# A change to a kernel

A Trainium2 kernel in raw Bass. Each change is traced through the code before it is run; then its result is given, and at the end why.

## The inputs

From the reference program:

~~~python
kernel_name = 'mk_gps_d1_gnn_r16_8e442d'
~~~

The reference program's inputs, by name, type and shape:

~~~text
x: float32 [3125, 256]
src: int32 [50000]
dst: int32 [50000]
edge_type_3: int32 [50000]
L0_gnn_conv_w: float32 [3, 3, 256, 256]
L0_gnn_gru_wih: float32 [3, 768, 256]
L0_gnn_gru_whh: float32 [3, 768, 256]
L0_gnn_gru_bih: float32 [3, 768]
L0_gnn_gru_bhh: float32 [3, 768]
L0_gnn_ln_gamma: float32 [256]
L0_gnn_ln_beta: float32 [256]
L0_mix_Wqkv: float32 [768, 256]
L0_mix_bqkv: float32 [768]
L0_mix_Wproj: float32 [256, 256]
L0_mix_bproj: float32 [256]
L0_mix_temperature: float32 [1, 8, 1, 1]
L0_ffn_Wg: float32 [256, 8]
L0_ffn_bg: float32 [8]
L0_ffn_W1: float32 [8, 256, 1024]
L0_ffn_b1: float32 [8, 1024]
L0_ffn_W2: float32 [8, 1024, 256]
L0_ffn_b2: float32 [8, 256]
~~~

## The kernel

This version passes the check below. Parts that the changes do not touch are left out, as marked.

~~~python
import concourse.bass as bass
from concourse import mybir
from contextlib import ExitStack
F32 = mybir.dt.float32
F16 = mybir.dt.float16
BF16 = mybir.dt.bfloat16
I16 = mybir.dt.int16
I32 = mybir.dt.int32
ALU = mybir.AluOpType
ACT = mybir.ActivationFunctionType
AX = mybir.AxisListType
N, C, E = 3125, 256, 50000
STEPS, TYPES = 3, 3
P = 128
KC = C // P
PT = 112
TILES = 28
NP = PT * TILES
GW = 4 * PT
GROUPS = NP // GW
LAST = N - PT * (TILES - 1)
# ... lines 22 to 39 left out
HEADS, HD = 8, 32
ND = HD // 2 + 1
FEAT = ND * HD + HD + 1
FCH = (FEAT + P - 1) // P
FP = FCH * P
VD = HD + 1
SC = float(HD) ** 0.25
# ... lines 47 to 50 left out
def counted(eng, sem, base):
    count = [0]
    def step(ins):
        count[0] += 1
        ins.then_inc(sem, 1)
        eng.wait_ge(sem, base + count[0])
        return count[0]
    return step
def scoped(nc, ctx):
    mine = []
    def sem(name):
        mine.append(nc.alloc_semaphore(name))
        return mine[-1]
# ... lines 64 to 68 left out
def gps_layer_kernel(nc, A):
    def sb(name, shape, dt=F32):
        return nc.alloc_sbuf_tensor(name, shape, dt)
    sem = nc.alloc_semaphore
# ... lines 73 to 77 left out
    sums = nc.dram_tensor("h_sums", [NP, C], F32).ap()
# ... lines 79 to 82 left out
    ident = sb("ident", [P, P])
    ones = sb("ones", [1, 512])
# ... lines 85 to 94 left out
    with nc.Block() as block:
        @block.gpsimd
        def _(e):
            e.memset(ident[:, :], 0.0).then_inc(s_z, 1)
            e.wait_ge(s_z, 1)
            e.affine_select(out=ident[:, :], in_=ident[:, :], compare_op=ALU.not_equal, fill=1.0,
                            base=0, pattern=[[-1, P]], channel_multiplier=1).then_inc(s_c, 1)
            e.memset(ones[:, :], 1.0).then_inc(s_c, 1)
            e.iota(iota_d[:, :], [[1, DT]], base=0, channel_multiplier=0).then_inc(s_c, 1)
        @block.vector
        def _(e):
            e.wait_ge(s_c, 3)
            for t in range(TYPES):
                e.tensor_scalar(iota_keys[:, t * DT:(t + 1) * DT], iota_d[:, :], TYPEKEY * t, None, ALU.add).then_inc(cdve, 1)
            e.wait_ge(cdve, 3)
    edge_tables(nc, A, ones, keys, bases, idx0, idx1, tab)
    with nc.sbuf_tensor("acc_mix", [PT, TILES, C], F32) as acc:
        with nc.sbuf_tensor("xnT", [P, KC, NP], F32) as xnT:
# ... lines 113 to 116 left out
    with nc.sbuf_tensor("acc", [PT, TILES, C], F32) as acc:
        gnn_out(nc, A, acc, acc_rows, sums)
        ffn(nc, A, acc, ident, ones, slots_in, slots_out, out)
def edge_tables(nc, A, ones, keys, bases, idx0, idx1, tab):
    with ExitStack() as ctx:
        sem = scoped(nc, ctx)
        def sb(name, shape, dt=F32):
            return ctx.enter_context(nc.sbuf_tensor(name, shape, dt))
        def ps(name, shape):
            return ctx.enter_context(nc.psum_tensor(name, shape, F32))
# ... lines 127 to 133 left out
        low, high, span = (sb(f"e_{n}", [1, NB]) for n in ("low", "high", "span"))
# ... lines 135 to 143 left out
        with nc.Block() as block:
# ... lines 145 to 155 left out
            def _(e):
                e.memset(anti[:, :], 0.0).then_inc(e_io, 1)
                e.wait_ge(e_io, 1)
                e.affine_select(out=anti[:, :], in_=anti[:, :], compare_op=ALU.not_equal, fill=1.0,
                                base=1 - P, pattern=[[1, P]], channel_multiplier=1).then_inc(e_io, 1)
# ... lines 161 to 223 left out
def normalise(nc, tag, acc, xnT, ident, load=None, rows=None, cols=None, keep=None):
    with ExitStack() as ctx:
        sem = scoped(nc, ctx)
# ... lines 227 to 231 left out
        xr = ctx.enter_context(nc.sbuf_tensor(f"{tag}_xr", [PT, 2, C], F32))
        pt = [ctx.enter_context(nc.psum_tensor(f"{tag}_pt{i}", [P, KC, 256], F32)) for i in range(2)]
        n_z, n_in, n_d, n_v, n_s, n_x, n_t, n_c, n_o, n_g, n_l, n_b = (sem(f"norm_{tag}_{n}") for n in (
            "zeroed", "loaded", "dve", "var", "std", "rows", "turned", "copied", "stored", "high", "low", "stats"))
        with nc.Block() as block:
            @block.vector
            def _(e):
# ... lines 239 to 241 left out
                with e.Fori(0, TILES) as i:
                    e.bn_stats(stats[:, bass.ds(i, 1), :].rearrange("p a c -> p (a c)"), acc[:, bass.ds(i, 1), :].rearrange("p a c -> p (a c)")).then_inc(n_b, 1)
# ... lines 244 to 249 left out
                e.sem_inc(n_v, 1)
                e.wait_ge(n_s, 1)
                step(e.reciprocal(rstd[:, :], std[:, :]))
                with e.Fori(0, TILES // 2) as pair:
                    i = pair * 2
                    for b in range(2):
# ... lines 256 to 258 left out
                        e.tensor_scalar(xr[:, b, :], acc[:, bass.ds(i + b, 1), :].rearrange("p a c -> p (a c)"),
                                        mv[:, bass.ds(i + b, 1), 0], rstd[:, bass.ds(i + b, 1)],
                                        ALU.subtract, ALU.mult).then_inc(n_x, 1)
                        if rows is not None:
                            e.wait_ge(n_g, i + b + 1)
                            e.tensor_tensor(gm[:, bass.ds(i + b, 1), C:2 * C].rearrange("p a c -> p (a c)"), xr[:, b, :],
                                            gm[:, bass.ds(i + b, 1), 0:C].rearrange("p a c -> p (a c)"), ALU.subtract).then_inc(n_l, 1)
            @block.scalar
            def _(e):
                e.wait_ge(n_v, 1)
                e.activation(std[:, :], rstd[:, :], ACT.Sqrt).then_inc(n_s, 1)
                if keep is not None:
                    e.sem_inc(n_g, 2)
                with e.Fori(0, TILES // 2) as pair:
                    i = pair * 2
                    for b in range(2):
                        e.wait_ge(n_x, i + b + 1)
                        if rows is not None:
                            e.activation(gm[:, bass.ds(i + b, 1), 0:C].rearrange("p a c -> p (a c)"), xr[:, b, :], ACT.Copy).then_inc(n_g, 1)
                        if keep is not None:
                            e.activation(keep[:, bass.ds(i + b, 1), :].rearrange("p a c -> p (a c)"), xr[:, b, :], ACT.Copy).then_inc(n_g, 1)
                        e.wait_ge(n_t, i + b + 3)
                        e.activation(xnT[:, :, bass.ds((i + b) * PT, PT)], pt[b][:, :, 0:PT], ACT.Copy).then_inc(n_c, 1)
            @block.tensor
            def _(e):
                e.sem_inc(n_c, 2)
                e.sem_inc(n_t, 2)
                with e.Fori(0, TILES // 2) as pair:
                    i = pair * 2
                    for b in range(2):
                        e.wait_ge(n_x, i + b + 1)
                        e.wait_ge(n_c, i + b + 1)
                        for k in range(KC):
                            last = e.transpose(pt[b][:, k, 0:PT], xr[:, b, k * P:(k + 1) * P], ident[0:PT, 0:PT])
                        last.then_inc(n_t, 1)
            @block.sync
            def _(e):
                if load is not None:
                    n = PT * (TILES - 1)
                    e.dma_start(acc[:, 0:TILES - 1, :], load[0:n, :].rearrange("(i p) c -> p i c", p=PT)).then_inc(n_in, 16)
                    e.wait_ge(n_z, 1)
                    e.dma_start(acc[0:LAST, TILES - 1, :], load[n:N, :]).then_inc(n_in, 16)
                    e.wait_ge(n_l, TILES)
                    e.dma_start(rows.rearrange("(i p) c -> p i c", p=PT), gm[:, :, :]).then_inc(n_o, 16)
                    e.wait_ge(n_c, TILES + 2)
                    e.dma_start(cols, xnT[:, :, :]).then_inc(n_o, 16)
                    e.wait_ge(n_o, 32)
def mix(nc, A, acc, xnT, ident, ones):
    with ExitStack() as ctx:
        m_parts = ctx.enter_context(nc.sbuf_tensor("moments", [P, HEADS * FCH, 3, VD], BF16))
        qT = [ctx.enter_context(nc.sbuf_tensor(f"q_cols{i}", [P, KC, NP], F16)) for i in range(2)]
        mix_moments(nc, A, xnT, ident, ones, m_parts, qT)
        yo = ctx.enter_context(nc.sbuf_tensor("mix_y", [PT, TILES, C], F32))
        mix_queries(nc, ident, m_parts, qT, yo)
        mix_project(nc, A, acc, ident, ones, yo)
def mix_moments(nc, A, xnT, ident, ones, m_parts, qT):
    with ExitStack() as ctx:
        sem = scoped(nc, ctx)
        def sb(name, shape, dt=F32):
# ... lines 318 to 509 stand in the diff
                step(e.tensor_tensor(M[:, :, :], M[:, :, :], m_parts[:, :, 0, :], ALU.subtract))
                step(e.tensor_copy(m_parts[:, :, 1, :], M[:, :, :]))
                step(e.tensor_tensor(m_parts[:, :, 2, :], M[:, :, :], m_parts[:, :, 1, :], ALU.subtract))
def mix_queries(nc, ident, m_parts, qT, yo):
    with ExitStack() as ctx:
        sem = scoped(nc, ctx)
        def sb(name, shape, dt=F32):
            return ctx.enter_context(nc.sbuf_tensor(f"mq_{name}", shape, dt))
        def ps(name, shape):
            return ctx.enter_context(nc.psum_tensor(f"mq_{name}", shape, F32))
        HPC = P // HD
        wrap = sb("wrap", [P, HPC, HD + HD // 2])
        sel = sb("sel", [P, HPC, FP], F16)
        rep = sb("rep", [P, HPC, P], F16)
        ones_row = sb("ones_row", [1, GW], F16)
        one_rows = sb("one_rows", [1, P], F16)
        a = [sb(f"a{b}", [P, GW]) for b in range(2)]
        F = [sb(f"F{c}", [P, GW]) for c in range(FCH)]
        zero = sb("zero", [1, P], F16)
        zero_y = sb("zero_y", [1, 4 * 3 * VD], F16)
        Fh = [[sb(f"Fh{b}{c}", [P, GW], F16) for c in range(FCH)] for b in range(2)]
        Fl = [[sb(f"Fl{b}{c}", [P, GW], F16) for c in range(FCH)] for b in range(2)]
        yr = sb("yr", [PT, 4, 1])
        ysum = sb("ysum", [PT, 4, VD])
        pa = ps("pa", [P, GW])
        pb = [ps(f"pb{c}", [P, GW]) for c in range(FCH)]
        py = [ps(f"py{b}", [PT, 4, 3, VD]) for b in range(2)]
        S = {n: sem(f"mq_{n}") for n in ("set", "ready", "a", "a_out", "b", "feat", "f_hi", "f_lo", "f_lo_pool", "y", "recip", "y_out")}
        TURNS = GROUPS * HEADS
        ON_POOL = (0, 1, 3)
        ON_DVE = [c for c in range(FCH) if c not in ON_POOL]
        def rows(c):
            return 2 * HD if c == FCH - 1 else P
        def turns(body, lead):
            def run(e):
                if lead:
                    lead(e, 0, 0)
                with e.Fori(0, TURNS // 2 - 1) as p:
                    for b in range(2):
                        body(e, p * 2 + b, b, True)
                body(e, TURNS - 2, 0, True)
                body(e, TURNS - 1, 1, False)
            return run
        with nc.Block() as block:
            @block.vector
            def _(e):
                step = counted(e, S["set"], 0)
                for hh in range(HPC):
                    step(e.tensor_copy(wrap[:, hh, 0:HD], ident[:, hh * HD:(hh + 1) * HD]))
                    step(e.tensor_copy(wrap[:, hh, HD:HD + HD // 2], ident[:, hh * HD:hh * HD + HD // 2]))
                step(e.memset(sel[:, :, :], 0.0))
                w4 = wrap[:, :, :].ap
                win = bass.AP(wrap[:, :, :].tensor, wrap[:, :, :].offset, [list(w4[0]), [HD + HD // 2, HPC], [1, ND], [1, HD]])
# ... lines 563 to 574 left out
                e.sem_inc(S["ready"], 1)
                e.sem_inc(S["f_lo"], len(ON_DVE))
                e.sem_inc(S["feat"], FCH + 1)
                e.sem_inc(S["y_out"], 2)
                def low(e, w, b, c):
                    e.wait_ge(S["f_hi"], w * FCH + c + 1 + FCH)
                    e.wait_ge(S["y"], w + 1)
                    e.tensor_tensor(Fl[b][c][0:rows(c), :], F[c][0:rows(c), :], Fh[b][c][0:rows(c), :], ALU.subtract).then_inc(S["f_lo"], 1)
                def features(e, w, b):
                    e.wait_ge(S["a_out"], w + 2)
                    for c in range(FCH):
                        u = w * FCH + c
                        e.wait_ge(S["b"], u + 1)
                        e.wait_ge(S["f_hi"], u + 1)
                        if c in ON_POOL:
                            e.wait_ge(S["f_lo_pool"], w * len(ON_POOL) + ON_POOL.index(c) + 1)
                        else:
                            e.wait_ge(S["f_lo"], w * len(ON_DVE) + ON_DVE.index(c) + 1)
                        e.tensor_tensor(F[c][0:rows(c), :], a[b][0:rows(c), :], pb[c][0:rows(c), :], ALU.mult).then_inc(S["feat"], 1)
# ... lines 594 to 611 left out
            def _(e):
                e.sem_inc(S["a_out"], 1)
                e.sem_inc(S["f_hi"], FCH)
                def high(e, w, b):
# ... lines 616 to 622 left out
                def body(e, w, b, more):
                    if more:
                        high(e, w + 1, 1 - b)
                turns(body, high)(e)
            @block.gpsimd
            def _(e):
                e.sem_inc(S["f_lo_pool"], len(ON_POOL))
                def low(e, w, b):
                    for c in ON_POOL:
                        e.wait_ge(S["f_hi"], w * FCH + c + 1 + FCH)
                        e.wait_ge(S["y"], w + 1)
                        e.tensor_tensor(Fl[b][c][0:rows(c), :], F[c][0:rows(c), :], Fh[b][c][0:rows(c), :], ALU.subtract).then_inc(S["f_lo_pool"], 1)
                def body(e, w, b, more):
                    if more:
                        low(e, w + 1, 1 - b)
                turns(body, low)(e)
            @block.tensor
            def _(e):
# ... lines 641 to 645 left out
                def factor(e, w, bank, s, o, last_chunk):
                    g, h = w // HEADS, w % HEADS
                    for i in range(2):
                        mm = e.matmul(bank[:, :], s[:, bass.ds(h % HPC, 1), o:o + P].rearrange("p a c -> p (a c)"),
                                      qT[i][:, bass.ds(h // HPC, 1), bass.ds(g * GW, GW)].rearrange("p a c -> p (a c)"),
                                      start=(i == 0), stop=(i == 1 and not last_chunk))
                    if last_chunk:
                        mm = e.matmul(bank[:, :], one_rows[:, :], ones_row[:, :], start=False, stop=True)
# ... lines 654 to 657 left out
                def multiply(e, w, b, c):
# ... lines 659 to 667 left out
                    for t in range(4):
                        for f, parts in ((Fh, 3), (Fl, 2)):
                            mm = e.matmul(py[b][:, t, 0:parts, :].rearrange("p i e -> p (i e)"), f[b][c][:, t * PT:(t + 1) * PT],
# ... lines 671 to 677 left out
                def body(e, w, b, more):
                    if more:
                        vector(e, w + 1, 1 - b)
                    for c in range(FCH):
                        if more:
                            rotated(e, w + 1, 1 - b, c)
                        mm = multiply(e, w, b, c)
                    mm.then_inc(S["y"], 1)
                turns(body, lead)(e)
def mix_project(nc, A, acc, ident, ones, yo):
    with ExitStack() as ctx:
        sem = scoped(nc, ctx)
        def sb(name, shape, dt=F32):
            return ctx.enter_context(nc.sbuf_tensor(f"mp_{name}", shape, dt))
        def ps(name, shape):
            return ctx.enter_context(nc.psum_tensor(f"mp_{name}", shape, F32))
# ... lines 694 to 699 left out
        S = {n: sem(f"mp_{n}") for n in ("in", "ys", "turned", "yT", "sum", "added")}
        PAIRS = TILES // 2
        def tiles(body):
            def run(e):
                with e.Fori(0, PAIRS - 1) as p:
                    for b in range(2):
                        body(e, p * 2 + b, b, True)
                body(e, TILES - 2, 0, True)
                body(e, TILES - 1, 1, False)
            return run
        with nc.Block() as block:
            @block.sync
            def _(e):
                e.dma_start(wp[:, :, :], A["WprojT"].rearrange("(k p) n -> p k n", p=P)).then_inc(S["in"], 16)
                e.dma_start(bp[:, :], A["L0_mix_bproj"].rearrange("(a n) -> a n", a=1)).then_inc(S["in"], 16)
            @block.scalar
            def _(e):
# ... lines 717 to 719 left out
                def body(e, i, b, more):
                    if more:
                        turn(e, i + 1, 1 - b)
                    e.wait_ge(S["turned"], i + 3)
                    e.wait_ge(S["sum"], i + 1)
                    e.activation(yT[b][:, :, :], pt[b][:, :, :], ACT.Copy).then_inc(S["yT"], 1)
# ... lines 726 to 728 left out
            def _(e):
                e.sem_inc(S["turned"], 2)
                e.sem_inc(S["sum"], 2)
                e.wait_ge(S["in"], 32)
                def turn(e, i, b):
                    e.wait_ge(S["ys"], i + 1)
                    e.wait_ge(S["yT"], i + 1)
                    for k in range(KC):
                        mm = e.transpose(pt[b][:, k, :], ys[b][:, k * P:(k + 1) * P], ident[0:PT, 0:PT])
                    mm.then_inc(S["turned"], 1)
                def body(e, i, b, more):
# ... lines 740 to 749 left out
            def _(e):
                e.sem_inc(S["yT"], 2)
                e.sem_inc(S["added"], 2)
                def body(e, i, b, more):
                    e.wait_ge(S["sum"], i + 3)
                    r = acc[:, bass.ds(i, 1), :].rearrange("p a c -> p (a c)")
                    e.tensor_tensor(r, r, po[b][:, :], ALU.add).then_inc(S["added"], 1)
                tiles(body)(e)
def gnn_weights(nc, A, products, acc, acc_rows):
    with ExitStack() as ctx:
        sem = scoped(nc, ctx)
        wm = ctx.enter_context(nc.sbuf_tensor("gw_wm", [P, TYPES, STEPS, KC, C], F32))
        wi = ctx.enter_context(nc.sbuf_tensor("gw_wi", [P, TYPES, KC, 3 * C], F32))
# ... lines 763 to 810 left out
        def sb(name, shape, dt=F32):
            return ctx.enter_context(nc.sbuf_tensor(f"g_{name}", shape, dt))
# ... lines 813 to 831 left out
        sem = scoped(nc, ctx)
        def sb(name, shape, dt=F32):
            return ctx.enter_context(nc.sbuf_tensor(f"g{s}_{name}", shape, dt))
        def ps(name, shape):
            return ctx.enter_context(nc.psum_tensor(f"g{s}_{name}", shape, F32))
        names = ("w_in", "b_in", "set", "onehot", "batch", "added", "tables", "paced", "cleared", "ended", "pr", "pz", "pi", "ph", "r", "z", "t1", "t2", "n", "d",
                 "dz", "hnew", "turn", "rows_hi", "rows_lo", "hsum", "row_store", "col_store", "base_in")
        S = {n: sem(f"g{s}_{n}") for n in names}
# ... lines 840 to 844 left out
        base = sb("base", [P, KC, GW]) if last_step else None
# ... lines 846 to 1077 left out
                    e.tensor_tensor(brz[:, :, :], bi[:, :, :], bh[:, :, :], ALU.add).then_inc(S["set"], 1)
                else:
                    e.sem_inc(S["set"], 1)
# ... lines 1081 to 1109 left out
        sem = scoped(nc, ctx)
        def sb(name, shape, dt=F32):
            return ctx.enter_context(nc.sbuf_tensor(f"go_{name}", shape, dt))
        gm = sb("sums", [PT, TILES, C])
# ... lines 1114 to 1124 left out
            def _(e):
                e.dma_start(gm[:, :, :], sums.rearrange("(i p) c -> p i c", p=PT)).then_inc(o_gm, 16)
                e.dma_start(gam[:, :], A["L0_gnn_ln_gamma"].rearrange("(a c) -> a c", a=1).to_broadcast([PT, C])).then_inc(o_in, 16)
                e.dma_start(bet[:, :], A["L0_gnn_ln_beta"].rearrange("(a c) -> a c", a=1).to_broadcast([PT, C])).then_inc(o_in, 16)
                e.dma_start(acc[:, :, :], acc_rows.rearrange("(i p) c -> p i c", p=PT)).then_inc(o_acc, 16)
            @block.scalar
            def _(e):
                e.wait_ge(o_v, 1)
                e.activation(std[:, :], rstd[:, :], ACT.Sqrt).then_inc(o_s, 1)
# ... lines 1134 to 1174 left out
        sem = scoped(nc, ctx)
        def sb(name, shape, dt=F32):
            return ctx.enter_context(nc.sbuf_tensor(f"fg_{name}", shape, dt))
        wg, bg = sb("wg", [P, KC, XPT]), sb("bg", [1, XPT])
        none = sb("none", [P, C])
        xs = [sb(f"xs{b}", [P, KC, PT]) for b in range(2)]
# ... lines 1181 to 1201 left out
            def _(e):
                e.iota(io_i[:, :], [[1, XPT]], base=0, channel_multiplier=0).then_inc(f_io, 1)
# ... lines 1204 to 1249 left out
        sem = scoped(nc, ctx)
        def sb(name, shape, dt=F32):
            return ctx.enter_context(nc.sbuf_tensor(f"fr_{name}", shape, dt))
        io_i, io = sb("io_i", [PT, XPT], I32), sb("io", [PT, XPT])
        before = sb("before", [PT, PT])
        column = sb("column", [PT, 1])
# ... lines 1256 to 1258 left out
        run = sb("run", [1, TILES + 1, XPT])
        count_i, count = sb("count_i", [1, XPT], I32), sb("count", [1, XPT])
        start = sb("start", [1, XPT + 1])
        base = sb("base", [1, XPT])
        offset = sb("offset", [1, TILES, XPT])
# ... lines 1264 to 1313 left out
            def _(e):
                e.wait_ge(r_taken, 1)
                flat = taken[:, :, :].rearrange("p t x -> p (t x)")
                e.matmul(pc[:, :], column[:, :], flat, start=True, stop=True).then_inc(r_count, 1)
                e.matmul(pr[:, :], before[:, :], flat, start=True, stop=False)
                e.wait_ge(r_off, 1)
                e.matmul(pr[:, :], ones[0:1, 0:PT], offset[:, :, :].rearrange("p t x -> p (t x)"), start=False, stop=True).then_inc(r_rank, 1)
def ffn_turn(nc, ident, slots_in, slotsT):
    with ExitStack() as ctx:
        sem = scoped(nc, ctx)
# ... lines 1324 to 1328 left out
        turned, copied = sem("ft_turned"), sem("ft_copied")
# ... lines 1330 to 1332 left out
            def _(e):
                with e.Fori(0, LOADS // 2) as pair:
                    for b in range(2):
                        n = pair * 2 + b
                        e.wait_ge(turned, n * H + H)
                        e.dma_start(xr[b][:, :, :], slots_in[bass.ds(n * PART * P, PART * P), :].rearrange("(a p) c -> p a c", p=P)).then_inc(loaded[b], 16)
# ... lines 1339 to 1353 left out
            def _(e):
                with e.Fori(0, LOADS) as n:
                    for q in range(H):
                        e.wait_ge(turned, n * H + q + 1 + 2 * H)
                        e.activation(slotsT[:, :, bass.ds(n * (PART * P) + q * 2 * P, 2 * P)], pt[q % 2][:, :, :], ACT.Copy).then_inc(copied, 1)
def ffn_experts(nc, A, slotsT, first_tile, slots_out):
    with ExitStack() as ctx:
        sem = scoped(nc, ctx)
        def sb(name, shape, dt=F32):
            return ctx.enter_context(nc.sbuf_tensor(f"f_{name}", shape, dt))
# ... lines 1364 to 1373 left out
        x_b, x_p1, x_h, x_p2, x_y, x_done = (sem(f"ffn_{n}") for n in ("bias", "hidden_sum", "hidden", "expert_sum", "rows", "expert_done"))
        NFT = SLOTS // ST
        def tiles(e, x):
            t0 = e.value_load(first_tile[0:1, x:x + 1], min_val=0, max_val=NFT - 1)
            t1 = e.value_load(first_tile[0:1, x + 1:x + 2], min_val=1, max_val=NFT)
            return e.Fori(t0, t1)
# ... lines 1380 to 1444 left out
        sem = scoped(nc, ctx)
# ... lines 1446 to 1451 left out
            def _(e):
                for n in range(2 * TILES):
                    if n >= RING:
                        e.wait_ge(used, n - RING + 1)
                    e.indirect_dma_start(y[n % RING][:, :], None, slots_out, bass.IndirectOffsetOnAxis(ap=pos[:, n % 2, n // 2:n // 2 + 1], axis=0)).then_inc(landed[n % RING], 16)
# ... lines 1457 to 1492 left out
    arrays, A = {}, {}
# ... lines 1494 to 1496 left out
        A[name] = nc.dram_tensor(f"in_{name}", a.shape, _mybir.dt.from_np(a.dtype), kind="ExternalInput").ap()
# ... lines 1498 to 1501 left out
~~~

## The check

Each version is built for the chip and then run in the instruction-level simulator with its race detector on. The run must end, and the outputs must be finite and agree with the reference within bounds. A version can fail by a data race, a semaphore race, a deadlock, NaN or inf, wrong values, a read of memory that it has not written, or a refusal by the build. The simulator fills memory that was never written with NaN and refuses most reads of bytes that still belong to an earlier tile. The race detector takes semaphore waits and drains, with what follows from them, as order. Queue order serves between TensorE's matmuls and transposes, except in the row-tile case below; on another engine it does not order a compute instruction's write after an earlier compute instruction's read, whatever the distance. It also counts as data races, when nothing orders them, two engines on one PSUM bank and 32-partition quadrant, reads included; two matmuls from different row tiles of one tiling mode into one bank and quadrant; and two Pool instructions in which different Q7 cores both read or both write the same 16 partitions, the cores being counted from each operand's start partition. A wait on an engine's compute instruction covers its earlier compute instructions. Most reads of SBUF or PSUM bytes last written under another tensor's name are refused, padding included.

## Change 1, to the kernel above

~~~diff
--- before.py
+++ after.py
@@ -318,192 +318,274 @@
             return ctx.enter_context(nc.sbuf_tensor(f"mk_{name}", shape, dt))
         def ps(name, shape):
             return ctx.enter_context(nc.psum_tensor(f"mk_{name}", shape, F32))
+        NF = ND * HD + HD
+        NW = NF + 1
+        HH = HEADS // 2
         w = sb("w", [P, KC, 3 * C])
-        wb = sb("wb", [1, 3 * C])
+        bq = sb("bq", [P, KC])
+        bkv = sb("bkv", [3, 2 * C])
+        part = [sb(f"part{i}", [3, 2 * C], BF16) for i in range(3)]
+        left = sb("left", [3, 2 * C])
+        three = sb("three", [3, 2 * C])
+        bias3 = sb("bias3", [3, 2 * C], BF16)
+        ones3 = sb("ones3", [3, PT], BF16)
+        block_sum = sb("block_sum", [P, P // HD])
+        block_ones = sb("block_ones", [P, P // HD, HD])
         temp = sb("temp", [P, HEADS])
         tsq = sb("tsq", [P, HEADS])
         factor = sb("factor", [P, HEADS, FCH])
         M = sb("M", [P, HEADS * FCH, VD])
-        mask = sb("mask", [PT, TILES])
-        xs = [sb(f"xs{b}", [P, KC, PT]) for b in range(2)]
-        sq = sb("sq", [PT, 2 * C])
-        ss = sb("ss", [PT, 3, 2 * HEADS])
-        one = sb("one", [PT, HEADS])
-        ext = sb("ext", [PT, HEADS, HD + HD // 2])
-        qn = sb("qn", [PT, C])
-        F = sb("F", [PT, HEADS, ND * HD + HD])
-        Fh, Fl = ([sb(f"F{n}{b}", [PT, HEADS, FP], F16) for b in range(2)] for n in "hl")
-        vf, vr = sb("vf", [PT, HEADS, VD]), sb("vr", [PT, HEADS, VD])
-        v = [[sb(f"v{b}{i}", [PT, HEADS, VD], BF16) for i in range(3)] for b in range(2)]
-        zero = sb("zero", [P, 15 * VD])
-        pqk = [ps(f"pqk{b}", [PT, 2 * C]) for b in range(2)]
-        pv = [ps(f"pv{b}", [PT, C]) for b in range(2)]
-        pm = [ps(f"pm{i}", [P, 15 * VD]) for i in range(3)]
-        pqt = ps("pqt", [P, KC, PT])
-        S = {n: sem(f"mk_{n}") for n in ("in", "set", "vset", "dve", "pool", "xs", "proj", "pfree", "sq", "ss", "sqrt", "qn", "qt",
-                                         "q_hi", "q_lo", "feat", "f_hi", "f_lo", "f_lo_pool", "vf", "v_parts", "mm", "out")}
-        NF = ND * HD + HD
-        H2 = HEADS // 2
-        PAIRS = TILES // 2
-        def tiles(body):
-            def run(e):
-                with e.Fori(0, PAIRS - 1) as p:
-                    for b in range(2):
-                        body(e, p * 2 + b, b, True)
-                body(e, TILES - 2, 0, True)
-                body(e, TILES - 1, 1, False)
-            return run
-        def ext_window():
-            a = ext[:, :, :].ap
-            return bass.AP(ext[:, :, :].tensor, ext[:, :, :].offset, [list(a[0]), [HD + HD // 2, HEADS], [1, ND], [1, HD]])
+        mask = sb("mask", [PT, 1])
+        one = sb("one", [PT, HEADS, 1])
+        qc = [sb(f"qc{b}", [P, GW]) for b in range(2)]
+        qs = [sb(f"qs{b}", [P, GW]) for b in range(2)]
+        qr = [sb(f"qr{b}", [P, GW]) for b in range(2)]
+        qn = [sb(f"qn{b}", [P, GW]) for b in range(2)]
+        sq = [sb(f"sq{b}", [PT, C]) for b in range(2)]
+        ss = [sb(f"ss{b}", [PT, 3, HEADS]) for b in range(2)]
+        ext = [sb(f"ext{b}", [PT, HEADS, HD + HD // 2]) for b in range(2)]
+        F = [sb(f"F{b}", [PT, HEADS, NW]) for b in range(2)]
+        vf = [sb(f"vf{b}", [PT, HEADS, VD]) for b in range(2)]
+        sums = sb("sums", [P, 5 * 512])
+        pm = [ps(f"pm{i}", [P, 512]) for i in range(5)]
+        pkv = [ps(f"pkv{b}", [PT, 2 * C]) for b in range(2)]
+        S = {n: sem(f"mk_{n}") for n in ("in", "zero", "mask", "set", "biased", "q_sum", "q_out", "q_norm", "q_root", "q_dve", "q_new", "q_hi", "q_lo",
+                                         "kv", "sq", "v", "ss", "root", "small", "ext", "wrap", "linear", "feat", "mm", "sums", "turned", "out")}
+        QT = GROUPS * KC
+        def column(h, f):
+            return (h // 2) * NW + f
+        def pieces(h):
+            a, b = column(h, 0), column(h, NW)
+            cut = (a // 512 + 1) * 512
+            return ((a, cut), (cut, b))
         with nc.Block() as block:
             @block.sync
             def _(e):
                 e.dma_start(w[:, :, :], A["WqkvT"].rearrange("(k p) n -> p k n", p=P)).then_inc(S["in"], 16)
-                e.dma_start(wb[:, :], A["L0_mix_bqkv"].rearrange("(a n) -> a n", a=1)).then_inc(S["in"], 16)
+                e.dma_start(bq[:, :], A["L0_mix_bqkv"][0:C].rearrange("(k p) -> p k", p=P)).then_inc(S["in"], 16)
+                e.dma_start(bkv[:, :], A["L0_mix_bqkv"][C:3 * C].rearrange("(a n) -> a n", a=1).to_broadcast([3, 2 * C])).then_inc(S["in"], 16)
                 e.dma_start(temp[:, :], A["L0_mix_temperature"].rearrange("a h b c -> (a b c) h").to_broadcast([P, HEADS])).then_inc(S["in"], 16)
             @block.gpsimd
             def _(e):
-                e.memset(mask[:, :], 1.0 / N).then_inc(S["set"], 1)
+                e.memset(mask[:, :], 1.0 / N).then_inc(S["zero"], 1)
+                e.wait_ge(S["zero"], 1)
+                e.affine_select(out=mask[:, :], in_=mask[:, :], compare_op=ALU.is_ge, fill=0.0, base=LAST - 1,
+                                pattern=[[0, 1]], channel_multiplier=-1).then_inc(S["mask"], 1)
+            @block.tensor
+            def _(e):
+                def project(i):
+                    if i >= 2:
+                        e.wait_ge(S["sq"], i - 1)
+                        e.wait_ge(S["v"], i - 1)
+                        e.wait_ge(S["ext"], i - 1)
+                    for k in range(KC):
+                        e.matmul(pkv[i % 2][:, :], xnT[:, k, i * PT:(i + 1) * PT], w[:, k, C:3 * C], start=(k == 0), stop=False)
+                    e.matmul(pkv[i % 2][:, :], ones3[:, :], bias3[:, :], start=False, stop=True).then_inc(S["kv"], 1)
+                def query(n):
+                    g, m = n // KC, n % KC
+                    if n >= 2:
+                        e.wait_ge(S["q_out"], 2 * (n - 1))
+                    for k in range(KC):
+                        mm = e.matmul(pm[n % 2][:, 0:GW], w[:, k, m * P:(m + 1) * P], xnT[:, k, g * GW:(g + 1) * GW], start=(k == 0), stop=(k == KC - 1))
+                    mm.then_inc(S["q_sum"], 1)
+                def norm(n):
+                    e.wait_ge(S["q_out"], 2 * (n + 1))
+                    if n >= 2:
+                        e.wait_ge(S["q_root"], n - 1)
+                    e.matmul(pm[2 + n % 2][:, 0:GW], block_ones[:, :, :].rearrange("p a b -> p (a b)"), qs[n % 2][:, :], start=True, stop=True).then_inc(S["q_norm"], 1)
+                e.wait_ge(S["in"], 16 * 4)
                 e.wait_ge(S["set"], 1)
-                m = mask[:, TILES - 1:TILES]
-                e.affine_select(out=m, in_=m, compare_op=ALU.is_ge, fill=0.0, base=LAST - 1,
-                                pattern=[[0, 1]], channel_multiplier=-1).then_inc(S["set"], 1)
-                e.sem_inc(S["v_parts"], 1)
-                e.wait_ge(S["vset"], 1)
-                none = zero[0:PT, 0:HEADS * VD].rearrange("p (h e) -> p h e", h=HEADS)
-                e.sem_inc(S["f_lo_pool"], 1)
-                def body(e, i, b, more):
-                    n = 3 * i
-                    e.wait_ge(S["vf"], i + 1)
-                    e.wait_ge(S["mm"], i + 1)
-                    e.tensor_tensor(v[b][0][:, :, :], vf[:, :, :], none, ALU.subtract).then_inc(S["pool"], 1)
-                    e.wait_ge(S["pool"], n + 1)
-                    e.tensor_tensor(vr[:, :, :], vf[:, :, :], v[b][0][:, :, :], ALU.subtract).then_inc(S["pool"], 1)
-                    e.wait_ge(S["pool"], n + 2)
-                    e.tensor_tensor(v[b][1][:, :, :], vr[:, :, :], none, ALU.subtract).then_inc(S["pool"], 1)
-                    e.wait_ge(S["pool"], n + 3)
-                    e.tensor_tensor(v[b][2][:, :, :], vr[:, :, :], v[b][1][:, :, :], ALU.subtract).then_inc(S["v_parts"], 1)
-                    e.wait_ge(S["f_hi"], 2 * i + 2)
-                    e.tensor_tensor(Fl[b][:, H2:HEADS, 0:NF], F[:, H2:HEADS, :], Fh[b][:, H2:HEADS, 0:NF], ALU.subtract).then_inc(S["f_lo_pool"], 1)
-                tiles(body)(e)
+                for n in range(QT):
+                    query(n)
+                    if n:
+                        norm(n - 1)
+                norm(QT - 1)
+                e.wait_ge(S["biased"], 1)
+                project(0)
+                project(1)
+                e.wait_ge(S["q_root"], QT)
+                for i in range(TILES):
+                    e.wait_ge(S["v"], i + 1)
+                    e.wait_ge(S["linear"], i + 1)
+                    e.wait_ge(S["feat"], i + 1)
+                    for h in range(0, HEADS, 2):
+                        for half in range(2):
+                            for d in range(2):
+                                a, b = pieces(h + d)[half]
+                                f = a - column(h + d, 0)
+                                mm = e.matmul(pm[a // 512][64 * d:64 * d + VD, a % 512:a % 512 + b - a], vf[i % 2][:, h + d, :], F[i % 2][:, h + d, f:f + b - a],
+                                              start=(i == 0 and a % 512 == 0), stop=(i == TILES - 1), skip_group_check=True)
+                    mm.then_inc(S["mm"], 1)
+                    if i + 2 < TILES:
+                        project(i + 2)
+                e.wait_ge(S["sums"], 10)
+                for m in range(3):
+                    for j in range(min(15, HEADS * FCH - 15 * m)):
+                        h, c = (15 * m + j) // FCH, (15 * m + j) % FCH
+                        r = 64 * (h % 2)
+                        o = column(h, c * P)
+                        mm = e.matmul(pm[m][:, j * VD:(j + 1) * VD], sums[r:r + VD, o:o + P], ident[r:r + VD, r:r + VD], start=(j == 0), stop=True, skip_group_check=True)
+                    mm.then_inc(S["turned"], 1)
             @block.scalar
             def _(e):
-                def load_x(e, i, b):
-                    e.wait_ge(S["proj"], i + 1)
-                    e.activation(xs[b][:, :, :], xnT[:, :, bass.ds(i * PT, PT)], ACT.Copy).then_inc(S["xs"], 1)
-                def body(e, i, b, more):
-                    e.wait_ge(S["proj"], i + 3)
-                    e.activation(sq[:, :], pqk[b][:, :], ACT.Square).then_inc(S["sq"], 1)
+                def query(n):
+                    m = n % KC
+                    e.wait_ge(S["q_sum"], n + 1)
+                    if n >= 2:
+                        e.wait_ge(S["q_norm"], n - 1)
+                        e.wait_ge(S["q_new"], n - 1)
+                    e.activation(qs[n % 2][:, :], pm[n % 2][:, 0:GW], ACT.Square, bias=bq[:, m:m + 1]).then_inc(S["q_out"], 1)
+                    e.activation(qc[n % 2][:, :], pm[n % 2][:, 0:GW], ACT.Identity, bias=bq[:, m:m + 1]).then_inc(S["q_out"], 1)
+                def root(n):
+                    e.wait_ge(S["q_norm"], n + 1)
+                    if n >= 2:
+                        e.wait_ge(S["q_new"], n - 1)
+                    e.activation(qr[n % 2][:, :], pm[2 + n % 2][:, 0:GW], ACT.Sqrt, scale=1.0 / (16 * SC * SC)).then_inc(S["q_root"], 1)
+                def high(n):
+                    g, m = n // KC, n % KC
+                    e.wait_ge(S["q_new"], n + 1)
+                    e.activation(qT[0][:, m, g * GW:(g + 1) * GW], qn[n % 2][:, :], ACT.Copy).then_inc(S["q_hi"], 1)
+                def spread(i):
+                    e.wait_ge(S["kv"], i + 1)
+                    if i >= 2:
+                        e.wait_ge(S["ss"], i - 1)
+                        e.wait_ge(S["mm"], i - 1)
+                    e.activation(sq[i % 2][:, :], pkv[i % 2][:, 0:C], ACT.Square).then_inc(S["sq"], 1)
+                    v = pkv[i % 2][:, C:2 * C].rearrange("p (h d) -> p h d", h=HEADS)
+                    if i < TILES - 1:
+                        e.activation(vf[i % 2][:, :, 1:VD], v, ACT.Copy, scale=1.0 / N).then_inc(S["v"], 1)
+                    else:
+                        e.wait_ge(S["mask"], 1)
+                        e.activation(vf[i % 2][:, :, 1:VD], v, ACT.Identity, scale=mask[:, 0:1])
+                        e.activation(vf[i % 2][:, :, 0:1], one[:, :, :], ACT.Identity, scale=mask[:, 0:1]).then_inc(S["v"], 1)
+                def scale(i):
                     e.wait_ge(S["ss"], i + 1)
-                    e.activation(ss[:, 1, :], ss[:, 0, :], ACT.Sqrt).then_inc(S["sqrt"], 1)
-                    if more:
-                        load_x(e, i + 1, 1 - b)
-                    e.wait_ge(S["mm"], i + 1)
-                    for half in range(2):
-                        e.wait_ge(S["feat"], 2 * i + half + 1)
-                        hs = slice(half * H2, (half + 1) * H2)
-                        e.activation(Fh[b][:, hs, 0:NF], F[:, hs, :], ACT.Copy).then_inc(S["f_hi"], 1)
-                    e.wait_ge(S["qt"], i + 2)
-                    e.activation(qT[0][:, :, bass.ds(i * PT, PT)], pqt[:, :, :], ACT.Copy).then_inc(S["q_hi"], 1)
-                load_x(e, 0, 0)
-                tiles(body)(e)
-            @block.tensor
-            def _(e):
-                e.sem_inc(S["proj"], 2)
-                e.sem_inc(S["qt"], 1)
-                e.sem_inc(S["mm"], 2)
-                e.wait_ge(S["in"], 16 * 3)
-                e.wait_ge(S["vset"], 1)
-                for m in range(3):
-                    e.matmul(pm[m][:, :], zero[:, 0:P], zero[:, :], start=True, stop=False, skip_group_check=True)
-                def project(e, i, b):
-                    e.wait_ge(S["xs"], i + 1)
-                    e.wait_ge(S["pfree"], i + 1)
-                    for o, bank, n in ((0, pqk[b], 2 * C), (2 * C, pv[b], C)):
-                        for k in range(KC):
-                            e.matmul(bank[:, :], xs[b][:, k, :], w[:, k, o:o + n], start=(k == 0), stop=False)
-                        mm = e.matmul(bank[:, :], ones[0:1, 0:PT], wb[:, o:o + n], start=False, stop=True)
-                    mm.then_inc(S["proj"], 1)
-                def body(e, i, b, more):
-                    e.wait_ge(S["qn"], i + 1)
-                    e.wait_ge(S["q_lo"], i + 1)
-                    for k in range(KC):
-                        mm = e.transpose(pqt[:, k, :], qn[:, k * P:(k + 1) * P], ident[0:PT, 0:PT])
-                    mm.then_inc(S["qt"], 1)
-                    if more:
-                        project(e, i + 1, 1 - b)
-                    e.wait_ge(S["f_lo"], i + 1)
-                    e.wait_ge(S["f_lo_pool"], i + 2)
-                    e.wait_ge(S["v_parts"], i + 2)
-                    for u in range(HEADS * FCH):
-                        h, c, j = u // FCH, u % FCH, u % 15
-                        for f, parts in ((Fh[b], v[b]), (Fl[b], v[b][0:2])):
-                            for part in parts:
-                                mm = e.matmul(pm[u // 15][:, j * VD:(j + 1) * VD], f[:, h, c * P:(c + 1) * P], part[:, h, :],
-                                              start=False, stop=False, skip_group_check=True)
-                    mm.then_inc(S["mm"], 1)
-                project(e, 0, 0)
-                tiles(body)(e)
+                    e.activation(ss[i % 2][:, 1, :], ss[i % 2][:, 0, :], ACT.Sqrt, scale=1.0 / (16 * SC * SC)).then_inc(S["root"], 1)
+                def copies(i):
+                    e.wait_ge(S["ext"], i + 1)
+                    e.activation(ext[i % 2][:, :, HD:HD + HD // 2], ext[i % 2][:, :, 0:HD // 2], ACT.Copy).then_inc(S["wrap"], 1)
+                    e.activation(F[i % 2][:, :, ND * HD:NF], ext[i % 2][:, :, 0:HD], ACT.Copy).then_inc(S["linear"], 1)
+                e.wait_ge(S["in"], 16 * 4)
+                e.wait_ge(S["set"], 1)
+                for n in range(QT + 2):
+                    if n < QT:
+                        query(n)
+                    if 0 < n <= QT:
+                        root(n - 1)
+                    if n > 1:
+                        high(n - 2)
+                spread(0)
+                scale(0)
+                for i in range(TILES):
+                    if i + 1 < TILES:
+                        spread(i + 1)
+                    copies(i)
+                    if i + 1 < TILES:
+                        scale(i + 1)
+                for m in range(5):
+                    e.wait_ge(S["mm"], TILES)
+                    e.activation(sums[0:VD, m * 512:(m + 1) * 512], pm[m][0:VD, :], ACT.Copy).then_inc(S["sums"], 1)
             @block.vector
             def _(e):
-                step = counted(e, S["vset"], 0)
-                step(e.memset(zero[:, :], 0.0))
-                step(e.memset(one[:, :], 1.0))
-                for f in Fh + Fl:
-                    step(e.memset(f[:, :, NF:FP], 0.0))
-                for f in Fh:
-                    step(e.memset(f[:, :, NF:NF + 1], 1.0))
-                e.wait_ge(S["in"], 16 * 3)
+                step = counted(e, S["small"], 0)
+                for hh in range(P // HD):
+                    step(e.tensor_reduce(block_sum[:, hh:hh + 1], ident[:, hh * HD:(hh + 1) * HD], AX.X, ALU.add))
+                step(e.tensor_copy(block_ones[:, :, :], block_sum[:, :].unsqueeze(2).to_broadcast([P, P // HD, HD])))
+                e.sem_inc(S["set"], 1)
+                e.memset(sums[:, :], 0.0)
+                e.memset(one[:, :, :], 1.0)
+                e.memset(ones3[:, :], 1.0)
+                for b in range(2):
+                    e.memset(vf[b][:, :, 0:1], 1.0 / N)
+                    e.memset(F[b][:, :, NF:NW], 1.0)
+                e.wait_ge(S["in"], 16 * 4)
+                step(e.tensor_copy(part[0][:, :], bkv[:, :]))
+                step(e.tensor_tensor(left[:, :], bkv[:, :], part[0][:, :], ALU.subtract))
+                step(e.tensor_copy(part[1][:, :], left[:, :]))
+                step(e.tensor_tensor(left[:, :], left[:, :], part[1][:, :], ALU.subtract))
+                step(e.tensor_copy(part[2][:, :], left[:, :]))
+                step(e.tensor_scalar(three[:, :], part[0][:, :], ident[0:3, 0:1], None, ALU.mult))
+                step(e.scalar_tensor_tensor(out=three[:, :], in0=part[1][:, :], scalar=ident[0:3, 1:2], in1=three[:, :], op0=ALU.mult, op1=ALU.add))
+                step(e.scalar_tensor_tensor(out=bias3[:, :], in0=part[2][:, :], scalar=ident[0:3, 2:3], in1=three[:, :], op0=ALU.mult, op1=ALU.add))
+                e.sem_inc(S["biased"], 1)
                 step(e.tensor_tensor(tsq[:, :], temp[:, :], temp[:, :], ALU.mult))
                 step(e.tensor_scalar(factor[:, :, :], tsq[:, :].unsqueeze(2).to_broadcast([P, HEADS, FCH]), 1.0 / 16, None, ALU.mult))
                 for c in (0, FCH - 1):
                     step(e.tensor_scalar(factor[0:HD, :, c], factor[0:HD, :, c], 0.5, None, ALU.mult))
                 step(e.tensor_scalar(factor[HD:2 * HD, :, FCH - 1], temp[HD:2 * HD, :], SC ** 2, None, ALU.mult))
-                step(e.memset(factor[2 * HD:3 * HD, :, FCH - 1], 16 * SC ** 4))
-                e.wait_ge(S["set"], 2)
-                e.sem_inc(S["pfree"], 2)
-                e.sem_inc(S["q_lo"], 1)
-                KS = 7
-                def body(e, i, b, more):
-                    step = counted(e, S["dve"], KS * i)
+                step(e.memset(factor[2 * HD:P, :, FCH - 1], 0.0))
+                step(e.memset(factor[2 * HD:2 * HD + 1, :, FCH - 1], 16 * SC ** 4))
+                def query(n):
+                    g, m = n // KC, n % KC
+                    q = counted(e, S["q_dve"], 2 * n)
+                    e.wait_ge(S["q_root"], n + 1)
+                    q(e.tensor_scalar(qr[n % 2][:, :], qr[n % 2][:, :], 1e-12 / (4 * SC * SC), None, ALU.max))
+                    q(e.reciprocal(qr[n % 2][:, :], qr[n % 2][:, :]))
+                    if n >= 2:
+                        e.wait_ge(S["q_hi"], n - 1)
+                        e.wait_ge(S["q_lo"], n - 1)
+                    e.wait_ge(S["q_out"], 2 * (n + 1))
+                    e.tensor_tensor(qn[n % 2][:, :], qc[n % 2][:, :], qr[n % 2][:, :], ALU.mult).then_inc(S["q_new"], 1)
+                def low(n):
+                    g, m = n // KC, n % KC
+                    e.wait_ge(S["q_hi"], n + 1)
+                    e.tensor_tensor(qT[1][:, m, g * GW:(g + 1) * GW], qn[n % 2][:, :], qT[0][:, m, g * GW:(g + 1) * GW], ALU.subtract).then_inc(S["q_lo"], 1)
+                def squares(i):
                     e.wait_ge(S["sq"], i + 1)
-                    e.tensor_reduce(ss[:, 0, :], sq[:, :].rearrange("p (h d) -> p h d", h=2 * HEADS), AX.X, ALU.add).then_inc(S["ss"], 1)
-                    e.wait_ge(S["v_parts"], i + 1)
-                    e.tensor_scalar(vf[:, :, 1:VD], pv[b][:, :].rearrange("p (h d) -> p h d", h=HEADS), mask[:, bass.ds(i, 1)], None, ALU.mult)
-                    e.tensor_scalar(vf[:, :, 0:1], one[:, :].unsqueeze(2), mask[:, bass.ds(i, 1)], None, ALU.mult).then_inc(S["vf"], 1)
-                    e.wait_ge(S["sqrt"], i + 1)
-                    step(e.tensor_scalar(ss[:, 2, 0:HEADS], ss[:, 1, 0:HEADS], SC, 1e-12, ALU.mult, ALU.max))
-                    step(e.tensor_scalar(ss[:, 2, HEADS:2 * HEADS], ss[:, 1, HEADS:2 * HEADS], 1e-12, None, ALU.max))
-                    step(e.reciprocal(ss[:, 2, :], ss[:, 2, :]))
-                    step(e.tensor_scalar(ss[:, 2, 0:HEADS], ss[:, 2, 0:HEADS], 4 * SC * SC, None, ALU.mult))
-                    step(e.tensor_scalar(ss[:, 2, HEADS:2 * HEADS], ss[:, 2, HEADS:2 * HEADS], 4 * SC, None, ALU.mult))
-                    e.wait_ge(S["qt"], i + 1)
-                    e.tensor_tensor(qn[:, :].rearrange("p (h d) -> p h d", h=HEADS), pqk[b][:, 0:C].rearrange("p (h d) -> p h d", h=HEADS),
-                                    ss[:, 2, 0:HEADS].unsqueeze(2).to_broadcast([PT, HEADS, HD]), ALU.mult).then_inc(S["qn"], 1)
-                    step(e.tensor_tensor(ext[:, :, 0:HD], pqk[b][:, C:2 * C].rearrange("p (h d) -> p h d", h=HEADS),
-                                         ss[:, 2, HEADS:2 * HEADS].unsqueeze(2).to_broadcast([PT, HEADS, HD]), ALU.mult))
-                    e.sem_inc(S["pfree"], 1)
-                    step(e.tensor_copy(ext[:, :, HD:HD + HD // 2], ext[:, :, 0:HD // 2]))
-                    win = ext_window()
-                    for half in range(2):
-                        if half:
-                            e.wait_ge(S["f_lo_pool"], i + 1)
-                        hs = slice(half * H2, (half + 1) * H2)
-                        e.tensor_copy(F[:, hs, ND * HD:NF], ext[:, hs, 0:HD])
-                        for h in range(half * H2, (half + 1) * H2):
-                            ins = e.tensor_tensor(F[:, h, 0:ND * HD].rearrange("p (d j) -> p d j", d=ND),
-                                                  ext[:, h, 0:HD].unsqueeze(1).to_broadcast([PT, ND, HD]), win[:, h, :, :], ALU.mult)
+                    if i >= 2:
+                        e.wait_ge(S["ext"], i - 1)
+                    e.tensor_reduce(ss[i % 2][:, 0, :], sq[i % 2][:, :].rearrange("p (h d) -> p h d", h=HEADS), AX.X, ALU.add).then_inc(S["ss"], 1)
+                def inverse(i):
+                    r = counted(e, S["out"], 2 * i)
+                    e.wait_ge(S["root"], i + 1)
+                    r(e.tensor_scalar(ss[i % 2][:, 2, :], ss[i % 2][:, 1, :], 1e-12 / (4 * SC), None, ALU.max))
+                    r(e.reciprocal(ss[i % 2][:, 2, :], ss[i % 2][:, 2, :]))
+                def extend(i):
+                    if i >= 2:
+                        e.wait_ge(S["feat"], i - 1)
+                        e.wait_ge(S["linear"], i - 1)
+                    e.wait_ge(S["kv"], i + 1)
+                    e.tensor_tensor(ext[i % 2][:, :, 0:HD], pkv[i % 2][:, 0:C].rearrange("p (h d) -> p h d", h=HEADS),
+                                    ss[i % 2][:, 2, :].unsqueeze(2).to_broadcast([PT, HEADS, HD]), ALU.mult).then_inc(S["ext"], 1)
+                def features(i, h):
+                    x = ext[i % 2]
+                    a = x[:, :, :].ap
+                    W = HD + HD // 2
+                    turned = bass.AP(x[:, :, :].tensor, x[:, h:h + 1, :].offset, [list(a[0]), [W, 2], [1, ND], [1, HD]])
+                    if h == 0:
+                        e.wait_ge(S["wrap"], i + 1)
+                        if i >= 2:
+                            e.wait_ge(S["mm"], i - 1)
+                    ins = e.tensor_tensor(F[i % 2][:, h:h + 2, 0:ND * HD].rearrange("p h (d j) -> p h d j", d=ND),
+                                          x[:, h:h + 2, 0:HD].unsqueeze(2).to_broadcast([PT, 2, ND, HD]), turned, ALU.mult)
+                    if h == HEADS - 2:
                         ins.then_inc(S["feat"], 1)
-                    e.wait_ge(S["f_hi"], 2 * i + 1)
-                    e.tensor_tensor(Fl[b][:, 0:H2, 0:NF], F[:, 0:H2, :], Fh[b][:, 0:H2, 0:NF], ALU.subtract).then_inc(S["f_lo"], 1)
-                    e.wait_ge(S["q_hi"], i + 1)
-                    e.tensor_tensor(qT[1][:, :, bass.ds(i * PT, PT)], pqt[:, :, :], qT[0][:, :, bass.ds(i * PT, PT)], ALU.subtract).then_inc(S["q_lo"], 1)
-                tiles(body)(e)
-                e.wait_ge(S["mm"], TILES + 2)
-                step = counted(e, S["out"], 0)
+                for n in range(QT + 1):
+                    if n < QT:
+                        query(n)
+                    if n:
+                        low(n - 1)
+                squares(0)
+                inverse(0)
+                extend(0)
+                for i in range(TILES):
+                    if i + 1 < TILES:
+                        squares(i + 1)
+                    features(i, 0)
+                    features(i, 2)
+                    if i + 1 < TILES:
+                        inverse(i + 1)
+                    features(i, 4)
+                    if i + 1 < TILES:
+                        extend(i + 1)
+                    features(i, 6)
+                for m in range(5):
+                    e.wait_ge(S["mm"], TILES)
+                    e.tensor_copy(sums[64:64 + VD, m * 512:(m + 1) * 512], pm[m][64:64 + VD, :]).then_inc(S["sums"], 1)
+                step = counted(e, S["out"], 2 * TILES)
                 for m in range(3):
                     n = min(15, HEADS * FCH - 15 * m)
+                    e.wait_ge(S["turned"], m + 1)
                     step(e.tensor_copy(M[:, 15 * m:15 * m + n, :], pm[m][:, 0:n * VD].rearrange("p (u e) -> p u e", e=VD)))
                 step(e.tensor_tensor(M[:, :, :], M[:, :, :], factor[:, :, :].rearrange("p h c -> p (h c)").unsqueeze(2).to_broadcast([P, HEADS * FCH, VD]), ALU.mult))
                 step(e.tensor_copy(m_parts[:, :, 0, :], M[:, :, :]))
~~~

### Trace

1. The diff, hunk by hunk.
- Sizes and allocations in `mix_moments`: ND=17, NF=576, NW=577. Doubled `F`, `vf`, `ext`, `sq`, `ss` and query buffers; `sums` [128, 2560]; PSUM `pm0..4` and `pkv0..1`, seven banks.
- sync: four loads. gpsimd: a one-column `mask`.
- tensor: `query`/`norm` through pm[0..3], `project` into pkv, moments into pm[0..4], then a turn of `sums` into pm[0..2].
- scalar: `query`, `root`, `high`, `spread`, `scale`, `copies`, then sums rows 0..32.
- vector: setup, bias split, factors, query scaling, `squares`/`inverse`/`extend`/`features`, sums rows 64..96, then `M`.

2. Setup. `block_sum` and `block_ones` are stepped, then `set` is incremented. The memsets of `sums`, `one`, `ones3`, `vf` and `F` carry no increment, but later stepped waits on the same engine cover them. `biased` rises after the `bias3` step. Rows 0, 1, 2 of `bias3` hold parts 0, 1, 2, because `ident[0:3, k:k+1]` picks one row each. `ones3` times `bias3` then sums the three parts. Four DMAs meet `16 * 4`. The setup closes.

3. Query pipeline. n=0,1 need no reuse wait. At n=2 the PE waits `q_out` >= 2, so pm[0] has been read by both activations of n=0. On scalar, n=2 waits `q_norm` >= 1 (qs[0] read) and `q_new` >= 1 (qc[0] read). `norm(2)` waits `q_root` >= 1. `qr` is rewritten only after `q_new` >= n-1, and `qn` only after `q_hi` and `q_lo` >= n-1. QT=14, and n=13 follows the same forms. Scalar trip n issues query(n), root(n-1), high(n-2); vector's low(n-1) waits for `q_hi` >= n, which scalar reaches on its trip n+1 without needing that low. Vector query(n) needs `q_hi` >= n-1, already issued. No cycle.

4. Do scalar and vector meet in one pkv bank? `spread(i)` reads pkv twice; `extend(i)` reads it after `inverse(i)` waited `root` >= i+1. The root activation follows spread(i) on scalar, and a wait on it covers the earlier ones. `project(i+2)` waits `sq`, `v` and `ext` >= i+1. That overlap is closed.

5. Are the moment buffers reused too early? For i=2, spread waits `ss` >= 1 and `mm` >= 1; features(2,0) waits `wrap` >= 3 and `mm` >= 1; extend(2) waits `feat` and `linear` >= 1. copies(i) writes `F[...ND*HD:NF]` only after `ext` >= i+1, and extend(i) itself came after `root` >= i+1, hence after spread(i)'s `mm` wait, so the PE has left F[i%2]. At i=27, spread(27) waits `mm` >= 26, which is tile 25, the last user of vf[1]. The order holds.

6. Accumulation regions. `column(h, f) = (h // 2) * NW + f`. Pairs start at 0, 577, 1154, 1731 and end at 2308. The pieces are 0..512, 512..577, 577..1024, 1024..1154, 1154..1536, 1536..1731, 1731..2048, 2048..2308. Each bank's first piece has a%512 == 0 and gets start=True at i=0; the second piece in a bank finds cleared bits. With d=0 the output takes partitions 0..32 (quadrants 0, 1), with d=1 64..96 (quadrants 2, 3), so starts do not clear each other, as the Trainium skill's PSUM page gives the zero region per bank and quadrant. The flags are sound.

7. Which bytes of pm[4] are written? Only the piece 2048..2308, columns 0..259. The queries and norms use pm[0] to pm[3], columns 0..447. Banks 0 to 3 are filled fully by moments. No printed line writes pm[4] columns 260..511, and nothing zeroes them.

8. Who reads them? At m=4 scalar runs `e.activation(sums[0:VD, m * 512:(m + 1) * 512], pm[m][0:VD, :], ACT.Copy)`, all 512 columns, and vector does the same with `pm[m][64:64 + VD, :]`. So 252 columns are read that nothing wrote under the name `mk_pm4`. If the bank was never touched they are NaN; if an earlier tensor (some `edge_tables` lines are left out) wrote it, the read is of another tensor's bytes. Does the memset of `sums` help? No: the copy overwrites columns 2308..2559 in those rows.

9. Would the values matter? For h=6 and h=7 with c=4, `o` = 1731 + 512 = 2243 and `sums[r:r+VD, o:o+P]` spans 2243..2370, so columns 2308..2370 enter and become rows 65..127 of `M`. `factor` is 0 there, but NaN times 0 is NaN. So the stray columns are not harmless padding even if the read is let through. For h<6 the surplus columns are the next pair's finite moments, and factor 0 removes them.

10. Final turn. pm[0] takes j=0..4 (h=0, r=0), then j=5..9 (h=1, r=64). K=33 starts at partition 0 or 64, so these are different row tiles of one tiling mode, each writing all 128 partitions of one bank, with no wait between them. The Trainium skill's PSUM page says different row tiles may not access one bank at the same time and that software must order them. This is a data race on every run, but it lies after `e.wait_ge(S["sums"], 10)`, hence after both m=4 copies.

11. Remaining places. M's copy waits `turned` >= m+1. Scalar and vector reads of pm[m] lie in different quadrants. `out` counts 2 per tile to 56, and the last steps start from 56. `sums` reaches 10 by five increments from each engine, and only the total is waited for. These close.

12. Weighing. Two faults are certain: the read of unwritten pm[4] columns and the row-tile race in the turn. The turn cannot start until the copies have completed, so the unwritten read is met first. The forecast is a refusal of, or NaN from, never-written PSUM bytes, with the row-tile race as the strongest alternative.

Verdict before the run: it reads memory that it has not written, or goes out of bounds (chance of passing: 4 in 100).

### Result

The version was refused by the build.

~~~text
ValueError: Your last dimension for in_L0_mix_bqkv ap.ap=[[1, 128], [128, 2]] isn't contiguous! This results in O(n) DMAs for 1 element each. Fix or silence with `dma_start(..., allow_slow_non_contiguous=True)` or `with nc.allow_non_contiguous_dma(reason=...)`, which add [1, 1] padding
  line 114, in gps_layer_kernel: mix(nc, A, acc, xnT, ident, ones)
  line 310, in mix: mix_moments(nc, A, xnT, ident, ones, m_parts, qT)
  line 362, in mix_moments: @block.sync
  line 365, in _: e.dma_start(bq[:, :], A["L0_mix_bqkv"][0:C].rearrange("(k p) -> p k", p=P)).then_inc(S["in"], 16)
~~~

## Trying a fix

The message gives the source of the `bq` load as [[1, 128], [128, 2]]: `rearrange("(k p) -> p k", p=P)` makes the last dimension KC=2 elements with a step of 128, so each element needs its own descriptor. The change set this off by adding that line. A repair must read the 256 query biases as one contiguous run. A [1, C] row does so, but then lies along the free dimension, so a K=1 matmul with `ones` can add it in `pm`, and both activations then drop `bias=`. Splitting the load into columns would keep the single elements. `bkv` and `temp` have unit last steps. Steps 8 and 10 stand behind this refusal: both copies need 2308 - 2048 = 260 columns at m=4, and one row tile would cure the turn.

~~~diff
--- before.py
+++ after.py
@@ -323,5 +323,5 @@
         HH = HEADS // 2
         w = sb("w", [P, KC, 3 * C])
-        bq = sb("bq", [P, KC])
+        bq = sb("bq", [1, C])
         bkv = sb("bkv", [3, 2 * C])
         part = [sb(f"part{i}", [3, 2 * C], BF16) for i in range(3)]
@@ -363,5 +363,5 @@
             def _(e):
                 e.dma_start(w[:, :, :], A["WqkvT"].rearrange("(k p) n -> p k n", p=P)).then_inc(S["in"], 16)
-                e.dma_start(bq[:, :], A["L0_mix_bqkv"][0:C].rearrange("(k p) -> p k", p=P)).then_inc(S["in"], 16)
+                e.dma_start(bq[:, :], A["L0_mix_bqkv"][0:C].rearrange("(a n) -> a n", a=1)).then_inc(S["in"], 16)
                 e.dma_start(bkv[:, :], A["L0_mix_bqkv"][C:3 * C].rearrange("(a n) -> a n", a=1).to_broadcast([3, 2 * C])).then_inc(S["in"], 16)
                 e.dma_start(temp[:, :], A["L0_mix_temperature"].rearrange("a h b c -> (a b c) h").to_broadcast([P, HEADS])).then_inc(S["in"], 16)
@@ -387,5 +387,6 @@
                         e.wait_ge(S["q_out"], 2 * (n - 1))
                     for k in range(KC):
-                        mm = e.matmul(pm[n % 2][:, 0:GW], w[:, k, m * P:(m + 1) * P], xnT[:, k, g * GW:(g + 1) * GW], start=(k == 0), stop=(k == KC - 1))
+                        e.matmul(pm[n % 2][:, 0:GW], w[:, k, m * P:(m + 1) * P], xnT[:, k, g * GW:(g + 1) * GW], start=(k == 0), stop=False)
+                    mm = e.matmul(pm[n % 2][:, 0:GW], bq[:, m * P:(m + 1) * P], ones[0:1, 0:GW], start=False, stop=True)
                     mm.then_inc(S["q_sum"], 1)
                 def norm(n):
@@ -425,5 +426,5 @@
                         r = 64 * (h % 2)
                         o = column(h, c * P)
-                        mm = e.matmul(pm[m][:, j * VD:(j + 1) * VD], sums[r:r + VD, o:o + P], ident[r:r + VD, r:r + VD], start=(j == 0), stop=True, skip_group_check=True)
+                        mm = e.matmul(pm[m][:, j * VD:(j + 1) * VD], sums[:, o:o + P], ident[:, r:r + VD], start=(j == 0), stop=True, skip_group_check=True)
                     mm.then_inc(S["turned"], 1)
             @block.scalar
@@ -435,6 +436,6 @@
                         e.wait_ge(S["q_norm"], n - 1)
                         e.wait_ge(S["q_new"], n - 1)
-                    e.activation(qs[n % 2][:, :], pm[n % 2][:, 0:GW], ACT.Square, bias=bq[:, m:m + 1]).then_inc(S["q_out"], 1)
-                    e.activation(qc[n % 2][:, :], pm[n % 2][:, 0:GW], ACT.Identity, bias=bq[:, m:m + 1]).then_inc(S["q_out"], 1)
+                    e.activation(qs[n % 2][:, :], pm[n % 2][:, 0:GW], ACT.Square).then_inc(S["q_out"], 1)
+                    e.activation(qc[n % 2][:, :], pm[n % 2][:, 0:GW], ACT.Copy).then_inc(S["q_out"], 1)
                 def root(n):
                     e.wait_ge(S["q_norm"], n + 1)
@@ -485,5 +486,6 @@
                 for m in range(5):
                     e.wait_ge(S["mm"], TILES)
-                    e.activation(sums[0:VD, m * 512:(m + 1) * 512], pm[m][0:VD, :], ACT.Copy).then_inc(S["sums"], 1)
+                    n = min(512, column(HEADS, 0) - m * 512)
+                    e.activation(sums[0:VD, m * 512:m * 512 + n], pm[m][0:VD, 0:n], ACT.Copy).then_inc(S["sums"], 1)
             @block.vector
             def _(e):
@@ -582,5 +584,6 @@
                 for m in range(5):
                     e.wait_ge(S["mm"], TILES)
-                    e.tensor_copy(sums[64:64 + VD, m * 512:(m + 1) * 512], pm[m][64:64 + VD, :]).then_inc(S["sums"], 1)
+                    n = min(512, column(HEADS, 0) - m * 512)
+                    e.tensor_copy(sums[64:64 + VD, m * 512:m * 512 + n], pm[m][64:64 + VD, 0:n]).then_inc(S["sums"], 1)
                 step = counted(e, S["out"], 2 * TILES)
                 for m in range(3):
~~~

The `bq` load becomes one contiguous row and `in` still reaches 64. The bias enters before `q_sum` rises, so both activations read the same sum as intended. Columns 2308 to 2559 of `sums` keep their zeros, and the turn reads all 128 rows, whose unselected entries are finite and meet zeros of `ident`. The row takes about 1 KiB more per partition. A further build refusal or a numerical bound in lines never yet run remains the main risk. Chance of passing: 75 in 100.

The patched version passed the check.

The run confirms the patched version as a whole, in the check and not on a chip. The contiguous row cures the refusal. The other three hunks, two for the 260 columns and one for the full 128-row turn, were not tested alone, so this run proves neither fault. One contiguous run of 256 was a choice and not the only way past the refusal, as "must" above has it: the message also lets the load be silenced with `allow_slow_non_contiguous=True`. The patch gives up the bias inside the two query activations, adds one K=1 matmul to each of the 14 queries, and keeps the rest of the change.

## Why change 1 failed

The rule comes from the message: in raw Bass, as here, the builder refuses a load whose last dimension is not contiguous unless it is silenced. The Trainium skill's DMA page gives the ground, one descriptor per element. Before the change, `wb` took the whole bias as one row with `"(a n) -> a n"`, and a K=1 matmul against `ones` added it, so no value had to be spread over partitions.

The trace in hindsight. Step 2 went wrong with "The setup closes." Its count of four DMAs is right, but it took the four source patterns as accepted.

Step 12 ranked only run-time faults, although a build refusal comes before any of them. The two it named were never reached by a run, since no program was built from the failing version.

Steps 7 to 9 recount correctly: the moments end at column 2308 of 2560, so both copies would have read 252 columns of `pm[4]` that no moment matmul writes. The patched version cuts both copies at `column(HEADS, 0)`, which is 2308, and leaves the later columns of `sums` at the memset zero. The mixed row tiles of step 10 are gone as well: `sums[:, o:o + P]` with `ident[:, r:r + VD]` uses all 128 rows, and `ident` selects the 33 that count.

To carry over. When a change adds a DMA or rearranges its access pattern, write out the [step, count] pairs and check that the last dimension has unit step, or that the refusal is silenced on purpose, before tracing any semaphore. Counting a load's completion increments says nothing about whether the builder accepts its pattern.
